# A change to a kernel

A Trainium2 kernel in raw Bass. Each change is traced through the code before it is run; then its result is given, and at the end why.

## The inputs

From the reference program:

~~~python
kernel_name = 'mk_sandwich_d2_jaxref_r8_48b1c0'
~~~

The reference program's inputs, by name, type and shape:

~~~text
L0_attn_x: float32 [2, 1024, 128]
L0_attn_mem: float32 [64, 128]
L0_attn_wq: float32 [128, 128]
L0_attn_wk: float32 [128, 128]
L0_attn_wv: float32 [128, 128]
L0_attn_wo: float32 [128, 128]
L0_attn_w1: float32 [512, 128]
L0_attn_b1: float32 [512]
L0_attn_w2: float32 [128, 512]
L0_attn_b2: float32 [128]
L0_attn_lin1: float32 [128, 128]
L0_attn_lin2: float32 [128, 128]
L0_attn_alpha: float32 []
L0_attn_theta: float32 []
L0_ffn_router_w: float32 [8, 128]
L0_ffn_Wg: float32 [8, 352, 128]
L0_ffn_Wu: float32 [8, 352, 128]
L0_ffn_Wd: float32 [8, 128, 352]
L1_attn_Wd_q_w: float32 [128, 64]
L1_attn_Wd_q_b: float32 [64]
L1_attn_Wu_q_w: float32 [64, 128]
L1_attn_Wu_q_b: float32 [128]
L1_attn_Wq_r_w: float32 [64, 128]
L1_attn_Wq_r_b: float32 [128]
L1_attn_Wk_r_w: float32 [128, 128]
L1_attn_Wk_r_b: float32 [128]
L1_attn_Wd_kv_w: float32 [128, 64]
L1_attn_Wd_kv_b: float32 [64]
L1_attn_Wu_k_w: float32 [64, 128]
L1_attn_Wu_k_b: float32 [128]
L1_attn_Wu_v_w: float32 [64, 128]
L1_attn_Wu_v_b: float32 [128]
L1_attn_Wo_w: float32 [128, 128]
L1_attn_Wo_b: float32 [128]
L1_ffn_W_r: float32 [128, 128]
L1_ffn_W_k: float32 [128, 128]
L1_ffn_W_v: float32 [128, 128]
L1_ffn_mu_r: float32 [128]
L1_ffn_mu_k: float32 [128]
~~~

## The kernel

This version passes the check below. Parts that the changes do not touch are left out, as marked.

~~~python
from contextlib import ExitStack
import numpy as np
import concourse.bass as bass
from concourse import mybir
F32 = mybir.dt.float32
BF16 = mybir.dt.bfloat16
U32 = mybir.dt.uint32
ALU = mybir.AluOpType
ACT = mybir.ActivationFunctionType
AX = mybir.AxisListType
P = 128
B, S, D = 2, 1024, 128
# ... lines 13 to 16 left out
TOK = B * S
TT = TOK // P
# ... lines 19 to 21 left out
KW = P + WIN
PADC = P * (T0 + 1)
E, TOPK, I = 8, 2, 352
# ... lines 25 to 30 stand in the diff
          ("w1T", HID), ("w2", HID), ("w2T", HID)]
PACK_B = [("lin1T", D), ("lin2T", D), ("routerT", E), ("expert_no", E),
          ("WgT", E * I), ("WuT", E * I), ("WdT", E * I // P * D)]
PACK_C = [("Wdown", D), ("Wuq", D), ("Wqr", D), ("Wqr_sw", D), ("Wuk", D), ("Wkr", D), ("Wkr_sw", D), ("Wuv", D),
# ... lines 35 to 43 left out
class Count:
    def __init__(self, sem):
        self.sem, self.n = sem, 0
    def add(self, ins):
        self.n += 1
        ins.then_inc(self.sem, 1)
        return self.n
def build(nc, packA, packB, packC, x_in, mem, out):
# ... lines 52 to 55 left out
    with ctx:
        def sb(name, shape, dt=F32, c=ctx):
            return c.enter_context(nc.sbuf_tensor(name, shape, dt))
        def sem(name):
            return ctx.enter_context(nc.semaphore(name))
# ... lines 61 to 63 left out
        def w(name):
            for off, t in held:
                if name in off:
                    a, n = off[name]
                    return t[:, a:a + n]
        ident = w("ident")
        idb = sb("idb", [P, P], BF16)
        X = sb("X", [P, TT, D])
        Y = sb("Y", [P, TT, D])
        stats, mv = sb("y_stats", [P, TT, 6]), sb("y_mv", [P, TT, 2])
        epsc = sb("epsc", [P, 1])
        ps = ctx.enter_context(nc.psum_tensor("ps", [P, 8, NB], F32))
        loaded_a, loaded_b, loaded_c, loaded_x = sem("loaded_a"), sem("loaded_b"), sem("loaded_c"), sem("loaded_x")
        y_summed, y_stats_done = sem("y_summed"), sem("y_stats_done")
        norm_sems = {n: sem("rn_" + n) for n in NORM_SEMS}
        def y_statistics(k):
            return RowStatistics(stats, mv, y_summed, y_stats_done, TT * k)
        first_layer(nc, sem, w, ident, idb, ps, X, Y, y_statistics(0), epsc, WA, WB, packA, packB, x_in, mem,
                    loaded_a, loaded_b, loaded_x)
# ... lines 83 to 95 stand in the diff
    for t in range(tiles):
        dve.wait_ge(chain.sem, last - tiles + 1 + t)
        n = chain.add(dve.bn_aggr(mv[:, t, :], stats[:, t, :]))
    return n
class RowStatistics:
    def __init__(self, stats, mv, summed, done, base):
        self.stats, self.mv, self.summed, self.done, self.base = stats, mv, summed, done, base
# ... lines 103 to 106 left out
    def results(self, dve, j):
        for t in range(4 * j, 4 * j + 4):
            dve.wait_ge(self.summed, self.base + t + 1)
            dve.bn_aggr(self.mv[:, t, :], self.stats[:, t, :]).then_inc(self.done, 1)
    def block(self, dve, src, j):
        self.sums(dve, src, j)
        self.results(dve, j)
    def wait_all(self, dve):
# ... lines 115 to 225 stand in the diff
    with ExitStack() as c0:
        def sb(name, shape, dt=F32):
            return c0.enter_context(nc.sbuf_tensor(name, shape, dt))
# ... lines 229 to 233 left out
        with ExitStack() as c:
            def sbi(name, shape, dt=F32):
                return c.enter_context(nc.sbuf_tensor(name, shape, dt))
            XR = sbi("XR", [P, T0, D])
            XN = sbi("XN", [P, T0, D])
# ... lines 239 to 243 left out
            stats, mv = sbi("stats", [P, T0, 6]), sbi("mv", [P, T0, 2])
            std, rstd = sbi("std", [P, T0, 1]), sbi("rstd", [P, T0, 1])
# ... lines 246 to 249 left out
            mem_in, dve_done, var_ready, std_ready = (sem("mem_in"), sem("l0_dve_done"), sem("l0_var_ready"),
                                                      sem("l0_std_ready"))
            x_padded = sem("x_padded")
            xn_ready, turned, xt_ready = sem("l0_xn_ready"), sem("l0_turned"), sem("l0_xt_ready")
# ... lines 254 to 261 left out
                def _(sp):
                    sp.dma_start(XR[NPM:P, 0, :], x_in[0:NPM, :]).then_inc(loaded_x, 16)
                    sp.dma_start(XR[:, 1:8, :], x_in[NPM:NPM + 7 * P, :].rearrange("(t p) d -> p t d", p=P)).then_inc(loaded_x, 16)
                    sp.dma_start(XR[0:NPM, 8, :], x_in[S - NPM:S, :]).then_inc(loaded_x, 16)
                    sp.dma_start(XR[:, 9:T0, :], x_in[S:TOK, :].rearrange("(t p) d -> p t d", p=P)).then_inc(loaded_x, 16)
                    for t, a, b in OWN:
                        sp.dma_start(XR[a:b, t, :], mem).then_inc(loaded_x, 16)
                        sp.dma_start(XN[a:b, t, :], mem).then_inc(mem_in, 16)
                    sp.dma_start(X[:, :, :], x_in.rearrange("(t p) d -> p t d", p=P)).then_inc(x_in_ready, 16)
                    sp.dma_start(WB[:, :], packB).then_inc(loaded_b, 16)
# ... lines 272 to 284 left out
                    def then(ins):
                        pool.wait_ge(cast, casts.add(ins))
# ... lines 287 to 380 left out
                    def turn(j):
                        if j >= 2:
                            pe.wait_ge(xt_ready, j - 1)
                        for t in range(4 * j, min(4 * j + 4, T0)):
                            pe.wait_ge(xn_ready, t + 1)
                            ins = pe.transpose(ps[:, j % 2, P * (t % 4):P * (t % 4 + 1)], XN[:, t, :], ident)
                        ins.then_inc(turned, 1)
# ... lines 388 to 423 left out
            SB = (0, 1)
# ... lines 425 to 595 left out
                def _(pool):
                    for g in range(T0):
                        if g:
                            pool.wait_ge(q["sums_done"], 2 * g)
                        pool.wait_ge(q["err_ready"], g + 1)
                        pool.tensor_tensor(errsum[:, :], errsum[:, :], err[:, :], ALU.add).then_inc(q["sums_done"], 1)
                        pool.wait_ge(q["dz_ready"], g + 1)
                        pool.tensor_tensor(dzsum[:, :], dzsum[:, :], dz[:, :], ALU.add).then_inc(q["sums_done"], 1)
        updated_mlp(nc, sem, w, ident, ps, XT, OT, dzsum, errsum, G1, G2, Y, y_stat, loaded_b)
def updated_mlp(nc, sem, w, ident, ps, XT, OT, dzsum, errsum, G1, G2, Y, y_stat, loaded_b):
    with ExitStack() as c:
        def sb(name, shape, dt=F32):
            return c.enter_context(nc.sbuf_tensor("um_" + name, shape, dt))
# ... lines 609 to 617 left out
        dve_done, bsum_ready, g2t_ready, g2s_ready, new_ready = (sem("um_dve_done"), sem("um_bsum_ready"),
                                                                 sem("um_g2t_ready"), sem("um_g2s_ready"), sem("um_new_ready"))
        z_ready, h_ready, swa_psum, swa_ready, mem_psum, mem_ready = (sem("um_z_ready"), sem("um_h_ready"), sem("um_swa_psum"),
                                                                      sem("um_swa_ready"), sem("um_mem_psum"), sem("um_mem_ready"))
        g_psum, tanh_ready, mg_ready, turned, y_ready = (sem("um_g_psum"), sem("um_tanh_ready"), sem("um_mg_ready"),
                                                         sem("um_turned"), sem("um_y_ready"))
        a_done = sem("um_a_done")
        NJ = TOK // NB
        cols = [SM * (j // 2) + NPM + NB * (j % 2) for j in range(NJ)]
        with nc.Block() as block:
# ... lines 628 to 722 left out
            def _(act):
                def y_of(j):
                    act.wait_ge(turned, j + 1)
                    act.activation(Y[:, 4 * j:4 * j + 4, :], ps[:, 6, :].rearrange("p (t d) -> p t d", d=D), ACT.Copy,
                                   scale=0.5).then_inc(y_ready, 1)
                act.wait_ge(new_ready, 4)
                for j in range(NJ):
# ... lines 730 to 742 left out
                    act.activation(t1[:, :], ps[:, 6, :], ACT.Tanh, scale=0.5).then_inc(tanh_ready, 1)
                    act.wait_ge(g_psum, 2 * j + 2)
                    act.activation(t2[:, :], ps[:, 7, :], ACT.Tanh, scale=0.5).then_inc(tanh_ready, 1)
                y_of(NJ - 1)
                act.wait_ge(y_ready, NJ)
def wait(eng, sem, value):
# ... lines 749 to 801 stand in the diff
        comb = nc.dram_tensor("comb", [NJ, E, 4, P], F32, kind="Internal").ap()
        sg, cw, h = sb("sg", [P, 2, NB]), sb("cw", [P, 2, NB]), sb("h", [P, 2, NB])
        yT = sb("yT", [P, NB])
        ct_psum, ct_out, comb_out, cb_ready, gu_ready, silu_ready, cw_ready, mixed, h_ready, down_done, yt_out, turned, y_out = (
            sem("ex_" + n) for n in ("ct_psum ct_out comb_out cb_ready gu_ready silu_ready cw_ready mixed h_ready down_done yt_out "
                                     "turned y_out").split())
        GB, UB, YB, TB = 0, 2, 6, 7
# ... lines 809 to 821 left out
            return NC * i + (ch - 4 if ch >= 4 else ch - 2 if ch < 2 else ch - 4) + 1
# ... lines 823 to 829 stand in the diff
                    wait(pe, silu_ready, n - 1)
# ... lines 831 to 839 left out
                def turn(i):
                    wait(pe, yt_out, i + 1)
                    if isinstance(i, int) and i == 0:
                        pe.wait_ge(ct_out, 1)
                    wait(pe, y_out, i)
                    for n in range(4):
                        ins = pe.transpose(ps[:, TB, P * n:P * (n + 1)], yT[:, P * n:P * (n + 1)], ident)
                    ins.then_inc(turned, 1)
# ... lines 848 to 853 stand in the diff
                            down(i - 1, NC + ch - 2)
                        if ch == 3 and not first:
                            turn(i - 1)
# ... lines 857 to 861 left out
                    down(NJ - 1, ch)
# ... lines 863 to 868 stand in the diff
                    wait(act, down_done, NC * (i + 1))
                    wait(act, turned, i)
                    act.activation(yT[:, :], ps[:, YB, :], ACT.Copy).then_inc(yt_out, 1)
                def y_of(i):
                    wait(act, turned, i + 1)
# ... lines 874 to 888 left out
                sum_out(NJ - 1)
# ... lines 890 to 895 stand in the diff
                        e, _ = owners(ch)
                        wait(pool, silu_ready, n + 1)
                        wait(pool, cb_ready, 16 * (E * i + e + 1))
                        wait(pool, h_ready, n - 1)
                        pool.tensor_tensor(cw[:, ch % 2, :], sg[:, ch % 2, :], CB[:, e, :], ALU.mult).then_inc(cw_ready, 1)
                body(0)
                with pool.Fori(1, NJ) as i:
# ... lines 903 to 908 stand in the diff
                        _, rest = owners(ch)
                        wait(dve, cw_ready, n + 1)
                        if rest:
                            e, a, b = rest
                            wait(dve, silu_ready, n + 1)
                            wait(dve, cb_ready, 16 * (E * i + e + 1))
# ... lines 915 to 930 left out
                y_stat.block(dve, Y, NJ - 1)
# ... lines 932 to 937 stand in the diff
                sp.wait_ge(comb_out, 16 * NJ)
                def body(i):
                    for e in range(E):
                        wait(sp, cb_ready, 16 * (E * i + e))
                        wait(sp, h_ready, NC * (i - 1) + last_chunk(e) + 1)
                        src = comb[bass.ds(i, 1), e, :, :].rearrange("o t p -> (o t p)")
                        sp.dma_start(CB[:, e, :], src.partition_broadcast(P)).then_inc(cb_ready, 16)
# ... lines 945 to 951 stand in the diff
    NR, MR = 9 * DH1, 96
    KR = MR + 3
    NQ = 3
    with ExitStack() as c0:
        def sb(name, shape, dt=F32):
            return c0.enter_context(nc.sbuf_tensor("sa_" + name, shape, dt))
        VA = sb("VA", [P, NG, KC, 4, DH1 + 1])
        ATT = sb("ATT", [P, B, KC, 4, 4 * DH1])
# ... lines 960 to 965 stand in the diff
        stacked, st_ready, zeroed = sem("sa_stacked"), sem("sm_st_ready"), sem("sm_zeroed")
        NSTACK = 2 * 3
        IT = 4 * KC + 4
        def stack_rows(pool, n):
            for k, (dst, a, b, value) in enumerate(((QS, 64, MR, 0.0), (KS, 64, MR, 0.0), (KS, MR, KR, 1.0))):
                pool.wait_ge(rows_set, 1 + 3 * n + k)
                pool.memset(dst[a:b, n, :, :], value).then_inc(rows_set, 1)
        def stack(sp, g):
            wait(sp, stacked, 16 * NSTACK * g)
            if not (isinstance(g, int) and g < NQ):
                sp.wait_ge(st_ready, 2 * (IT * (g - NQ + 1) + 3))
            for i in range(3):
                rows = slice(3 * DH1 * i, 3 * DH1 * (i + 1))
                q_i = parts_q[i, bass.ds(DH1 * g, DH1), :].unsqueeze(0).to_broadcast([3, DH1, 4 * S])
                for dst, src in ((QS, q_i), (KS, parts_k[:, bass.ds(DH1 * g, DH1), :])):
                    sp.dma_start(dst[rows, bass.ds(g % NQ, 1), :, :].rearrange("r o h n -> r (o h n)"), src).then_inc(stacked, 16)
# ... lines 982 to 991 stand in the diff
                sem("sp_" + n) for n in "qk_ready first_part rest_ready second_part split".split())
            NJ = TOK // NB
# ... lines 994 to 999 stand in the diff
                    pool.memset(VG[:, :, :, :], 0.0).then_inc(zeroed, 1)
                    pool.memset(MS[:, :, :, :], 0.0).then_inc(zeroed, 1)
                    pool.wait_ge(zeroed, 2)
                @block.tensor
                def _(pe):
                    def down(j):
# ... lines 1006 to 1012 stand in the diff
# ... lines 1013 to 1027 left out
                def _(act):
                    def compressed(j):
# ... lines 1030 to 1036 stand in the diff
                        for k in range(2):
# ... lines 1038 to 1040 left out
                            act.activation(SPL[:, j % 2, k, 0, :], qk[:, u % 2, :], ACT.Copy).then_inc(first_part, 1)
                            act.wait_ge(rest_ready, u + 1)
                            act.activation(SPL[:, j % 2, k, 1, :], rest[:, u % 2, :], ACT.Copy).then_inc(second_part, 1)
                @block.vector
                def _(dve):
                    chain = Count(dve_done)
                    def third_part(u):
# ... lines 1048 to 1053 stand in the diff
                        cos, sin = w("cos")[:, pos], w("sin")[:, pos]
                        for k, (bank, psum, read, bs) in enumerate((((1, 2, 3), q_psum, q_read, ("b_uq", "b_qr", "b_qr_sw")),
# ... lines 1056 to 1076 left out
                        for n in range(4):
                            ins = dve.tensor_tensor(VA[:, 4 * b:4 * b + 4, kc + n, :, 0:DH1],
# ... lines 1079 to 1087 left out
                def _(sp):
                    for j in range(NJ):
                        b, pos = j // 2, slice(NB * (j % 2), NB * (j % 2 + 1))
                        for k, parts in enumerate((parts_q, parts_k)):
                            sp.wait_ge(split, 2 * j + k + 1)
                            dst = parts[:, D // 4 * b:D // 4 * (b + 1), :].rearrange("i r (h n) -> (r h) i n", h=4)
                            sp.dma_start(dst[:, :, pos], SPL[:, j % 2, k, :, :]).then_inc(parts_out[j % 2], 16)
                        if j == 1:
                            sp.wait_ge(parts_out[0], 16 * 2)
                            sp.wait_ge(parts_out[1], 16 * 2)
# ... lines 1098 to 1104 stand in the diff
        (st_used, pv_done, s_ready, smax_done, ms_ready, vg_ready, ou_ready, turned, small_done,
         rd_ready) = (sem("sm_" + n) for n in
                              "st_used pv_done s_ready smax_done ms_ready vg_ready ou_ready turned small_done rd_ready".split())
# ... lines 1108 to 1139 left out
        with nc.Block() as block:
            @block.sync
            def _(sp):
                for k in range(2):
                    sp.wait_ge(parts_out[k], 16 * TOK // NB)
                for g in range(1, NQ):
                    sp.wait_ge(rows_set, 1 + 3 * (g + 1))
                    stack(sp, g)
                with sp.Fori(NQ, NG) as g:
                    stack(sp, g)
            @block.gpsimd
            def _(pool):
                def values(g):
                    wait(pool, pv_done, SLOTS * g)
                    pool.tensor_copy(VG[:, :, :, 0:DH1 + 1],
                                     VA[:, bass.ds(g, 1), :, :, :].rearrange("p o k h d -> p (o k) h d")).then_inc(vg_ready, 1)
                values(0)
                pool.wait_ge(vg_ready, 1)
                for n in range(1, NQ):
                    stack_rows(pool, n)
                pool.wait_ge(rows_set, 1 + 3 * NQ)
                with pool.Fori(1, NG) as g:
                    values(g)
# ... lines 1163 to 1202 left out
                def turn(g, n):
                    wait(pe, ou_ready, 2 * g + n + 1)
                    for qt in range(4):
                        ins = pe.transpose(ps[:, PV + n, P * qt:P * (qt + 1)], OU[:, NB * n + P * qt:NB * n + P * (qt + 1)], ident)
                    ins.then_inc(turned, 1)
# ... lines 1208 to 1238 left out
            def _(act):
# ... lines 1240 to 1247 left out
                def body(g, first, last):
                    s = 0
                    for k, (kind, kc, h) in enumerate(items(last)):
# ... lines 1251 to 1254 left out
                        for n in range(2):
                            act.wait_ge(st_ready, at + n)
                            wait(act, pv_done, SLOTS * g + 4 * (kc - 2) + 2 * (n + 1))
                            act.activation(PR[:, kc % 2, h, NB * n:NB * (n + 1)], ps[:, ST + n, :], ACT.Exp,
                                           scale=SCALE).then_inc(st_used, 1)
# ... lines 1260 to 1271 left out
            def _(dve):
# ... lines 1273 to 1278 left out
                def split_maxima(g, h):
                    par, base = h % 2, 4 * (4 * g + h)
# ... lines 1281 to 1316 left out
                body(NG - 1, False, True)
# ... lines 1318 to 1324 stand in the diff
            def _(pe):
                for j in range(TT // 4):
# ... lines 1327 to 1337 left out
            def _(act):
                for j in range(TT // 4):
                    act.wait_ge(t_ready, j + 1)
                    wait(act, o_ready, j - 1)
                    act.activation(attT[:, j % 2, :, :], ps[:, j % 2, :].rearrange("p (t d) -> p t d", d=P), ACT.Copy).then_inc(t_out, 1)
            @block.vector
            def _(dve):
                for j in range(TT // 4):
                    dve.wait_ge(o_ready, j + 1)
                    dve.tensor_tensor(Y[:, 4 * j:4 * j + 4, :], ps[:, 2 + j % 2, :].rearrange("p (t d) -> p t d", d=D),
                                      w("b_o_row").unsqueeze(1).to_broadcast([P, 4, D]), ALU.add).then_inc(y_ready, 1)
# ... lines 1349 to 1359 stand in the diff
        r, kr, ka, o = sb("r", [P, 2, NB]), sb("kr", [P, 2, NB]), sb("ka", [P, 2, NB]), sb("o", [P, 2, NB])
        one_minus, shifted, zero, mixed = sem("cm_one_minus"), sem("cm_shifted"), sem("cm_zero"), sem("cm_mixed")
        rk_ready, r_out, k_out, ka_ready, v_ready, o_ready, turned, y_ready = (
            sem("cm_" + n) for n in "rk_ready r_out k_out ka_ready v_ready o_ready turned y_ready".split())
        with nc.Block() as block:
            @block.vector
            def _(dve):
                dve.tensor_scalar(om[:, 0:1], w("mu_r"), -1.0, 1.0, ALU.mult, ALU.add).then_inc(one_minus, 1)
                dve.tensor_scalar(om[:, 1:2], w("mu_k"), -1.0, 1.0, ALU.mult, ALU.add).then_inc(one_minus, 1)
                dve.wait_ge(zero, 4)
                def mix(j):
                    cols = slice(NB * j, NB * (j + 1))
                    for n, (mu, p, x) in enumerate((("mu_r", pr, xr), ("mu_k", pk, xk))):
# ... lines 1373 to 1378 stand in the diff
                    dve.wait_ge(k_out, j + 1)
                    wait(dve, v_ready, j - 1)
                    dve.tensor_tensor(ka[:, j % 2, :], kr[:, j % 2, :], kr[:, j % 2, :], ALU.mult).then_inc(ka_ready, 1)
# ... lines 1382 to 1385 left out
                    wait(dve, turned, j - 1)
                    dve.tensor_tensor(o[:, j % 2, :], r[:, j % 2, :], ps[:, 4 + j % 2, :], ALU.mult).then_inc(o_ready, 1)
                    if j >= 2:
                        dve.wait_ge(y_ready, j - 1)
                        y_stat.block(dve, Y, j - 2)
# ... lines 1391 to 1402 stand in the diff
                    pe.wait_ge(mixed, 2 * (j + 1))
                    wait(pe, r_out, j - 1)
# ... lines 1405 to 1410 stand in the diff
                    wait(pe, y_ready, j - 1)
                    for n in range(4):
                        ins = pe.transpose(ps[:, 6 + j % 2, P * n:P * (n + 1)], o[:, j % 2, P * n:P * (n + 1)], ident)
                    ins.then_inc(turned, 1)
                for j in range(NJ):
# ... lines 1416 to 1420 left out
                    if j:
                        turn(j - 1)
                turn(NJ - 1)
            @block.scalar
# ... lines 1425 to 1430 stand in the diff
                def y_of(j):
                    act.wait_ge(turned, j + 1)
# ... lines 1433 to 1440 stand in the diff
                    act.activation(kr[:, j % 2, :], ps[:, 2 + j % 2, :], ACT.Relu).then_inc(k_out, 1)
                    wait(act, o_ready, j - 1)
                    act.activation(r[:, j % 2, :], ps[:, j % 2, :], ACT.Sigmoid).then_inc(r_out, 1)
                    if j + 2 < NJ:
                        shift(j + 2)
# ... lines 1446 to 1452 stand in the diff
        a = np.asarray(parts[name])
# ... lines 1454 to 1457 left out
def _layout(x):
    def col(v):
        return np.asarray(v).reshape(-1, 1)
    def rows(v, n=P):
# ... lines 1462 to 1495 left out
    cc = {
# ... lines 1497 to 1527 left out
~~~

## The check

Each version is built for the chip and then run in the instruction-level simulator with its race detector on. The run must end, and the outputs must be finite and agree with the reference within bounds. A version can fail by a data race, a semaphore race, a deadlock, NaN or inf, wrong values, a read of memory that it has not written, or a refusal by the build. The simulator fills memory that was never written with NaN and refuses most reads of bytes that still belong to an earlier tile.

## Change 1, to the kernel above

~~~diff
--- before.py
+++ after.py
@@ -25,6 +25,7 @@
 NH1, DH1 = 16, 8
 DC = 64
 NB = 512
+NJT = TOK // NB
 EPS = 1e-5
 PACK_A = [("woT", D), ("wqT", D), ("wkT", D), ("wvT", D), ("ident", P), ("headmask", NH0), ("b1row", HID),
           ("b2row", D), ("alpha", 1), ("theta", 1), ("b1col", HC), ("b2col", 1), ("ones", 1), ("masks", 3 * KW), ("ones3", P),
@@ -83,13 +84,11 @@
         WC = sb("WC", [P, nC])
         held.append((offC, WC))
         XNT = sb("XNT", [P, TOK])
-        residual_norm(nc, norm_sems, ident, ps, X, Y, mv, XNT, epsc, 0)
-        experts(nc, sem, w, ident, ps, XNT, Y, y_statistics(1), loaded_b, WC, packC, loaded_c)
-        residual_norm(nc, norm_sems, ident, ps, X, Y, mv, XNT, epsc, 1)
-        second_attention(nc, sem, w, ident, idb, ps, XNT, Y, y_statistics(2), loaded_c)
-        residual_norm(nc, norm_sems, ident, ps, X, Y, mv, XNT, epsc, 2)
-        channel_mix(nc, sem, w, ident, ps, XNT, Y, y_statistics(3))
-        residual_norm(nc, norm_sems, ident, ps, X, Y, mv, None, epsc, 3, out)
+        def norm(number, c, banks, out=None):
+            return ResidualNorm(nc, c, norm_sems, ident, ps, X, Y, y_statistics(number), XNT, epsc, number, banks, out)
+        experts(nc, sem, w, ident, ps, XNT, Y, norm, y_statistics(1), loaded_b, WC, packC, loaded_c)
+        second_attention(nc, sem, w, ident, idb, ps, XNT, Y, norm, y_statistics(2), loaded_c)
+        channel_mix(nc, sem, w, ident, ps, XNT, Y, norm, y_statistics(3), out)
 def norm_statistics(dve, chain, src, tiles, stats, mv):
     for t in range(tiles):
         last = chain.add(dve.bn_stats(stats[:, t, :], src[:, t, :]))
@@ -115,111 +114,122 @@
         dve.wait_ge(self.done, self.base + TT)
 NORM_SEMS = {"std_ready": TT // 4, "factors": TT // 2, "std2_ready": TT // 4, "factors2": TT // 2, "xp_ready": TT, "x_summed": TT, "x_stats": TT,
              "x_ready": TT // 4, "xn_ready": TT - 4, "xn_last": 4, "turned": TT // 4, "evac": TT // 4, "stored": 0}
-def residual_norm(nc, sems, ident, ps, X, Y, mv, XNT, epsc, number, out=None):
-    NJ = TT // 4
-    with ExitStack() as c:
+class ResidualNorm:
+    def __init__(self, nc, c, sems, ident, ps, X, Y, y_stat, XNT, epsc, number, banks, out=None):
         def sb(name, shape, dt=F32):
             return c.enter_context(nc.sbuf_tensor("r%d_" % number + name, shape, dt))
-        std, rstd, shift = sb("std", [P, TT, 1]), sb("rstd", [P, TT, 1]), sb("shift", [P, TT, 1])
-        stats2, mv2 = sb("stats2", [P, TT, 6]), sb("mv2", [P, TT, 2])
-        std2, rstd2, shift2 = sb("std2", [P, TT, 1]), sb("rstd2", [P, TT, 1]), sb("shift2", [P, TT, 1])
-        XP = sb("XP", [P, TT, D])
-        XN = sb("XN", [P, TT, D])
-        def at_least(eng, name, value):
-            eng.wait_ge(sems[name], NORM_SEMS[name] * number + value)
-        block = c.enter_context(nc.Block())
-        four = [slice(4 * j, 4 * j + 4) for j in range(NJ)]
-        @block.vector
-        def _(dve):
-            own = RowStatistics(stats2, mv2, sems["x_summed"], sems["x_stats"], TT * number)
-            def factors(j, src, std, rstd, shift, deviation, ready):
-                at_least(dve, deviation, j + 1)
-                dve.reciprocal(rstd[:, four[j], :], std[:, four[j], :]).then_inc(sems[ready], 1)
-                at_least(dve, ready, 2 * j + 1)
-                dve.scalar_tensor_tensor(out=shift[:, four[j], :], in0=src[:, four[j], 0:1], scalar=-1.0, in1=rstd[:, four[j], :],
-                                         op0=ALU.mult, op1=ALU.mult).then_inc(sems[ready], 1)
-            def factors_y(j):
-                factors(j, mv, std, rstd, shift, "std_ready", "factors")
-            def sum_x(j):
-                for t in range(4 * j, 4 * j + 4):
-                    dve.scalar_tensor_tensor(out=XP[:, t, :], in0=Y[:, t, :], scalar=rstd[:, t, :], in1=X[:, t, :],
-                                             op0=ALU.mult, op1=ALU.add).then_inc(sems["xp_ready"], 1)
-                at_least(dve, "xp_ready", 4 * j + 4)
-                own.block(dve, XP, j)
-            def factors_x(j):
-                factors(j, mv2, std2, rstd2, shift2, "std2_ready", "factors2")
-            for j in range(NJ):
-                factors_y(j)
-            for j in range(NJ):
-                if out is None:
-                    sum_x(j)
-                    if j:
-                        factors_x(j - 1)
-                else:
-                    at_least(dve, "xp_ready", 4 * j + 4)
-                    dve.tensor_tensor(X[:, four[j], :], X[:, four[j], :], XP[:, four[j], :], ALU.add).then_inc(sems["x_ready"], 1)
-            if out is None:
-                factors_x(NJ - 1)
-                at_least(dve, "factors2", 2 * NJ)
-                for t in range(4 * (NJ - 1), TT):
-                    dve.tensor_scalar(XN[:, t, :], XP[:, t, :], rstd2[:, t, :], shift2[:, t, :], ALU.mult,
-                                      ALU.add).then_inc(sems["xn_last"], 1)
-        @block.scalar
-        def _(act):
-            def scaled(dst, src, scale, bias, ready):
-                for t in range(4 * j, 4 * j + 4):
-                    act.activation(dst[:, t, :], src[:, t, :], ACT.Identity, bias=bias[:, t, :], scale=scale[:, t, :]).then_inc(sems[ready], 1)
-            for j in range(NJ):
-                act.activation(std[:, four[j], :], mv[:, four[j], 1:2], ACT.Sqrt, bias=epsc[:, :]).then_inc(sems["std_ready"], 1)
-            if out is not None:
-                for j in range(NJ):
-                    at_least(act, "factors", 2 * j + 2)
-                    scaled(XP, Y, rstd, shift, "xp_ready")
+        self.sems, self.ident, self.ps, self.X, self.Y, self.XNT, self.epsc = sems, ident, ps, X, Y, XNT, epsc
+        self.number, self.banks, self.out, self.y_stat, self.mv = number, banks, out, y_stat, y_stat.mv
+        self.std, self.rstd, self.shift = sb("std", [P, TT, 1]), sb("rstd", [P, TT, 1]), sb("shift", [P, TT, 1])
+        self.XP = sb("XP", [P, TT, D])
+        if out is None:
+            self.mv2 = sb("mv2", [P, TT, 2])
+            self.own = RowStatistics(sb("stats2", [P, TT, 6]), self.mv2, sems["x_summed"], sems["x_stats"], TT * number)
+            self.std2, self.rstd2, self.shift2 = sb("std2", [P, TT, 1]), sb("rstd2", [P, TT, 1]), sb("shift2", [P, TT, 1])
+            self.XN = sb("XN", [P, TT, D])
+    def at_least(self, eng, name, value):
+        eng.wait_ge(self.sems[name], NORM_SEMS[name] * self.number + value)
+    def factors(self, dve, j, src, std, rstd, shift, deviation, ready):
+        g = slice(4 * j, 4 * j + 4)
+        self.at_least(dve, deviation, j + 1)
+        dve.reciprocal(rstd[:, g, :], std[:, g, :]).then_inc(self.sems[ready], 1)
+        self.at_least(dve, ready, 2 * j + 1)
+        dve.scalar_tensor_tensor(out=shift[:, g, :], in0=src[:, g, 0:1], scalar=-1.0, in1=rstd[:, g, :],
+                                 op0=ALU.mult, op1=ALU.mult).then_inc(self.sems[ready], 1)
+    def factors_y(self, dve, j):
+        self.factors(dve, j, self.mv, self.std, self.rstd, self.shift, "std_ready", "factors")
+    def factors_x(self, dve, j):
+        self.factors(dve, j, self.mv2, self.std2, self.rstd2, self.shift2, "std2_ready", "factors2")
+    def sum_x(self, dve, j):
+        for t in range(4 * j, 4 * j + 4):
+            dve.scalar_tensor_tensor(out=self.XP[:, t, :], in0=self.Y[:, t, :], scalar=self.rstd[:, t, :], in1=self.X[:, t, :],
+                                     op0=ALU.mult, op1=ALU.add).then_inc(self.sems["xp_ready"], 1)
+        self.at_least(dve, "xp_ready", 4 * j + 4)
+        self.own.block(dve, self.XP, j)
+    def vector(self, dve):
+        for j in range(NJT):
+            self.factors_y(dve, j)
+        for j in range(NJT):
+            self.sum_x(dve, j)
+            if j:
+                self.factors_x(dve, j - 1)
+        self.factors_x(dve, NJT - 1)
+        self.at_least(dve, "factors2", 2 * NJT)
+        for t in range(TT - 4, TT):
+            dve.tensor_scalar(self.XN[:, t, :], self.XP[:, t, :], self.rstd2[:, t, :], self.shift2[:, t, :], ALU.mult,
+                              ALU.add).then_inc(self.sems["xn_last"], 1)
+    def deviation_y(self, act, j):
+        g = slice(4 * j, 4 * j + 4)
+        act.wait_ge(self.y_stat.done, self.y_stat.base + 4 * j + 4)
+        act.activation(self.std[:, g, :], self.mv[:, g, 1:2], ACT.Sqrt, bias=self.epsc[:, :]).then_inc(self.sems["std_ready"], 1)
+    def deviation_x(self, act, j):
+        g = slice(4 * j, 4 * j + 4)
+        self.at_least(act, "x_stats", 4 * j + 4)
+        act.activation(self.std2[:, g, :], self.mv2[:, g, 1:2], ACT.Sqrt, bias=self.epsc[:, :]).then_inc(self.sems["std2_ready"], 1)
+    def scaled(self, act, j, dst, src, scale, bias, ready):
+        for t in range(4 * j, 4 * j + 4):
+            act.activation(dst[:, t, :], src[:, t, :], ACT.Identity, bias=bias[:, t, :], scale=scale[:, t, :]).then_inc(self.sems[ready], 1)
+    def xnt_of(self, act, j):
+        self.at_least(act, "turned", j + 1)
+        act.activation(self.XNT[:, NB * j:NB * (j + 1)], self.ps[:, self.banks[j], :], ACT.Copy).then_inc(self.sems["evac"], 1)
+    def scalar(self, act, after):
+        for j in range(NJT):
+            self.deviation_y(act, j)
+        self.deviation_x(act, 0)
+        for j in range(NJT):
+            if j + 1 < NJT:
+                self.deviation_x(act, j + 1)
+                self.at_least(act, "factors2", 2 * j + 2)
+                self.scaled(act, j, self.XN, self.XP, self.rstd2, self.shift2, "xn_ready")
+            if j:
+                self.xnt_of(act, j - 1)
+                after(j - 1)
+        self.xnt_of(act, NJT - 1)
+        after(NJT - 1)
+    def gpsimd(self, pool):
+        for j in range(NJT):
+            g = slice(4 * j, 4 * j + 4)
+            self.at_least(pool, "factors", 2 * j + 2)
+            self.at_least(pool, "xp_ready", 4 * j + 4)
+            pool.tensor_tensor(self.X[:, g, :], self.XP[:, g, :], self.shift[:, g, :].to_broadcast([P, 4, D]),
+                               ALU.add).then_inc(self.sems["x_ready"], 1)
+        self.at_least(pool, "x_ready", NJT)
+    def turn(self, pe, j):
+        for n in range(4):
+            t = 4 * j + n
+            if j < NJT - 1:
+                self.at_least(pe, "xn_ready", t + 1)
             else:
-                def deviation(j):
-                    at_least(act, "x_stats", 4 * j + 4)
-                    act.activation(std2[:, four[j], :], mv2[:, four[j], 1:2], ACT.Sqrt, bias=epsc[:, :]).then_inc(sems["std2_ready"], 1)
-                deviation(0)
-                for j in range(NJ):
-                    if j + 1 < NJ:
-                        deviation(j + 1)
-                    if j + 1 < NJ:
-                        at_least(act, "factors2", 2 * j + 2)
-                        scaled(XN, XP, rstd2, shift2, "xn_ready")
-                    if j:
-                        at_least(act, "turned", j)
-                        act.activation(XNT[:, NB * (j - 1):NB * j], ps[:, j - 1, :], ACT.Copy).then_inc(sems["evac"], 1)
-                at_least(act, "turned", NJ)
-                act.activation(XNT[:, NB * (NJ - 1):NB * NJ], ps[:, NJ - 1, :], ACT.Copy).then_inc(sems["evac"], 1)
-                at_least(act, "evac", NJ)
-        @block.gpsimd
-        def _(pool):
-            if out is None:
-                for j in range(NJ):
-                    at_least(pool, "factors", 2 * j + 2)
-                    at_least(pool, "xp_ready", 4 * j + 4)
-                    pool.tensor_tensor(X[:, four[j], :], XP[:, four[j], :], shift[:, four[j], :].to_broadcast([P, 4, D]),
-                                       ALU.add).then_inc(sems["x_ready"], 1)
-                at_least(pool, "x_ready", NJ)
-        @block.tensor
-        def _(pe):
-            if out is None:
-                for t in range(TT):
-                    if t < TT - 4:
-                        at_least(pe, "xn_ready", t + 1)
-                    else:
-                        at_least(pe, "xn_last", t + 1 - (TT - 4))
-                    ins = pe.transpose(ps[:, t // 4, P * (t % 4):P * (t % 4 + 1)], XN[:, t, :], ident)
-                    if t % 4 == 3:
-                        ins.then_inc(sems["turned"], 1)
-        @block.sync
-        def _(sp):
-            if out is not None:
-                rows = out.rearrange("(t p) d -> p t d", p=P)
-                for j in range(NJ):
-                    at_least(sp, "x_ready", j + 1)
-                    sp.dma_start(rows[:, four[j], :], X[:, four[j], :]).then_inc(sems["stored"], 16)
-                at_least(sp, "stored", 16 * NJ)
+                self.at_least(pe, "xn_last", n + 1)
+            ins = pe.transpose(self.ps[:, self.banks[j], P * n:P * (n + 1)], self.XN[:, t, :], self.ident)
+        ins.then_inc(self.sems["turned"], 1)
+    def last_scalar(self, act):
+        for j in range(NJT):
+            self.deviation_y(act, j)
+        for j in range(NJT // 2):
+            self.at_least(act, "factors", 2 * j + 2)
+            self.scaled(act, j, self.XP, self.Y, self.rstd, self.shift, "xp_ready")
+    def last_vector(self, dve):
+        for j in range(NJT):
+            self.factors_y(dve, j)
+        for j in range(NJT // 2):
+            for t in range(TT // 2 + 4 * j, TT // 2 + 4 * j + 4):
+                self.at_least(dve, "factors", 2 * (t // 4) + 2)
+                dve.tensor_scalar(self.XP[:, t, :], self.Y[:, t, :], self.rstd[:, t, :], self.shift[:, t, :], ALU.mult,
+                                  ALU.add).then_inc(self.sems["xn_ready"], 1)
+            self.last_sum(dve, j, "xp_ready", 4 * j + 4)
+        for j in range(NJT // 2):
+            self.last_sum(dve, NJT // 2 + j, "xn_ready", 4 * j + 4)
+    def last_sum(self, dve, j, name, count):
+        g = slice(4 * j, 4 * j + 4)
+        self.at_least(dve, name, count)
+        dve.tensor_tensor(self.X[:, g, :], self.X[:, g, :], self.XP[:, g, :], ALU.add).then_inc(self.sems["x_ready"], 1)
+    def store(self, sp):
+        rows = self.out.rearrange("(t p) d -> p t d", p=P)
+        for j in range(NJT):
+            self.at_least(sp, "x_ready", j + 1)
+            sp.dma_start(rows[:, 4 * j:4 * j + 4, :], self.X[:, 4 * j:4 * j + 4, :]).then_inc(self.sems["stored"], 16)
+        self.at_least(sp, "stored", 16 * NJT)
 def first_layer(nc, sem, w, ident, idb, ps, X, Y, y_stat, epsc, WA, WB, packA, packB, x_in, mem,
                 loaded_a, loaded_b, loaded_x):
     SCALE = 1.0 / float(np.sqrt(DH0).astype(np.float32))
@@ -749,53 +759,17 @@
     if isinstance(value, int) and value <= 0:
         return
     eng.wait_ge(sem, value)
-def experts(nc, sem, w, ident, ps, XNT, Y, y_stat, loaded_b, WC, packC, loaded_c):
+def experts(nc, sem, w, ident, ps, XNT, Y, norm, y_stat, loaded_b, WC, packC, loaded_c):
     with ExitStack() as c:
         def sb(name, shape, dt=F32):
             return c.enter_context(nc.sbuf_tensor("ex_" + name, shape, dt))
+        n0 = norm(0, c, (0, 1, 2, 3))
+        comb_ready = sem("ex_comb_ready")
         L, M8, I8 = sb("L", [P, TT, E]), sb("M8", [P, TT, 8]), sb("I8", [P, TT, 8], U32)
         IF = sb("IF", [P, TT, 2])
         dd, ee, dn, w1, w2 = (sb(n, [P, TT, 1]) for n in ("dd", "ee", "dn", "w1", "w2"))
         c1, c2, C1, C2, COMB = (sb(n, [P, TT, E]) for n in ("c1", "c2", "C1", "C2", "COMB"))
         dve_done, logits_ready, d_ready, e_ready = sem("ex_dve_done"), sem("ex_logits_ready"), sem("ex_d_ready"), sem("ex_e_ready")
-        with nc.Block() as block:
-            @block.sync
-            def _(sp):
-                sp.dma_start(WC[:, :], packC).then_inc(loaded_c, 16)
-            @block.tensor
-            def _(pe):
-                pe.wait_ge(loaded_b, 16)
-                for t in range(TT):
-                    ins = pe.matmul(ps[:, 0, E * t:E * (t + 1)], XNT[:, P * t:P * (t + 1)], w("routerT"), start=True, stop=True)
-                ins.then_inc(logits_ready, 1)
-            @block.scalar
-            def _(act):
-                act.wait_ge(d_ready, 1)
-                act.activation(ee[:, :, :], dd[:, :, :], ACT.Exp).then_inc(e_ready, 1)
-            @block.vector
-            def _(dve):
-                chain = Count(dve_done)
-                def then(ins):
-                    dve.wait_ge(dve_done, chain.add(ins))
-                dve.wait_ge(logits_ready, 1)
-                then(dve.tensor_copy(L[:, :, :], ps[:, 0, 0:TT * E].rearrange("p (t e) -> p t e", e=E)))
-                for t in range(TT):
-                    n = chain.add(dve.max(M8[:, t, :], L[:, t, :]))
-                dve.wait_ge(dve_done, n)
-                for t in range(TT):
-                    n = chain.add(dve.max_index(I8[:, t, :], M8[:, t, :], L[:, t, :]))
-                then(dve.tensor_tensor(dd[:, :, :], M8[:, :, 1:2], M8[:, :, 0:1], ALU.subtract))
-                dve.nop().then_inc(d_ready, 1)
-                dve.wait_ge(e_ready, 1)
-                then(dve.tensor_scalar(dn[:, :, :], ee[:, :, :], 1.0, None, ALU.add))
-                then(dve.reciprocal(w1[:, :, :], dn[:, :, :]))
-                then(dve.tensor_tensor(w2[:, :, :], ee[:, :, :], w1[:, :, :], ALU.mult))
-                then(dve.tensor_copy(IF[:, :, :], I8[:, :, 0:2]))
-                no = w("expert_no").unsqueeze(1).to_broadcast([P, TT, E])
-                for k, (cc, CC, ww) in enumerate(((c1, C1, w1), (c2, C2, w2))):
-                    then(dve.tensor_tensor(cc[:, :, :], IF[:, :, k:k + 1].to_broadcast([P, TT, E]), no, ALU.is_equal))
-                    then(dve.tensor_tensor(CC[:, :, :], cc[:, :, :], ww[:, :, :].to_broadcast([P, TT, E]), ALU.mult))
-                then(dve.tensor_tensor(COMB[:, :, :], C1[:, :, :], C2[:, :, :], ALU.add))
         NJ, NC = TOK // NB, E * I // P
         combT = sb("combT", [P, P])
         CB = sb("CB", [P, E, NB])
@@ -823,7 +797,18 @@
         with nc.Block() as block:
             @block.tensor
             def _(pe):
-                pe.transpose(ps[:, TB, 0:P], COMB[:, :, :].rearrange("p t e -> p (t e)"), ident).then_inc(ct_psum, 1)
+                def logits(j):
+                    n0.at_least(pe, "evac", j + 1)
+                    for t in range(4 * j, 4 * j + 4):
+                        ins = pe.matmul(ps[:, TB, E * t:E * (t + 1)], XNT[:, P * t:P * (t + 1)], w("routerT"), start=True, stop=True)
+                    if j == NJT - 1:
+                        ins.then_inc(logits_ready, 1)
+                pe.wait_ge(loaded_b, 16)
+                for j in range(NJT):
+                    n0.turn(pe, j)
+                    if j:
+                        logits(j - 1)
+                logits(NJT - 1)
                 def gate_up(i, ch):
                     n = NC * i + ch
                     x = XNT[:, bass.ds(NB * i, NB)]
@@ -848,6 +833,9 @@
                 def body(i, first):
                     for ch in range(NC):
                         gate_up(i, ch)
+                        if ch == 1 and first:
+                            pe.wait_ge(comb_ready, 1)
+                            pe.transpose(ps[:, TB, 0:P], COMB[:, :, :].rearrange("p t e -> p (t e)"), ident).then_inc(ct_psum, 1)
                         if ch >= 2:
                             down(i, ch - 2)
                         elif not first:
@@ -863,6 +851,9 @@
                 turn(NJ - 1)
             @block.scalar
             def _(act):
+                n0.scalar(act, lambda j: None)
+                act.wait_ge(d_ready, 1)
+                act.activation(ee[:, :, :], dd[:, :, :], ACT.Exp).then_inc(e_ready, 1)
                 act.wait_ge(ct_psum, 1)
                 act.activation(combT[:, :], ps[:, TB, 0:P], ACT.Copy).then_inc(ct_out, 1)
                 def sum_out(i):
@@ -890,6 +881,7 @@
                 y_of(NJ - 1)
             @block.gpsimd
             def _(pool):
+                n0.gpsimd(pool)
                 def body(i):
                     for ch in range(NC):
                         n = NC * i + ch
@@ -903,6 +895,30 @@
                     body(i)
             @block.vector
             def _(dve):
+                n0.vector(dve)
+                chain = Count(dve_done)
+                def then(ins):
+                    dve.wait_ge(dve_done, chain.add(ins))
+                dve.wait_ge(logits_ready, 1)
+                then(dve.tensor_copy(L[:, :, :], ps[:, TB, 0:TT * E].rearrange("p (t e) -> p t e", e=E)))
+                for t in range(TT):
+                    n = chain.add(dve.max(M8[:, t, :], L[:, t, :]))
+                dve.wait_ge(dve_done, n)
+                for t in range(TT):
+                    n = chain.add(dve.max_index(I8[:, t, :], M8[:, t, :], L[:, t, :]))
+                then(dve.tensor_tensor(dd[:, :, :], M8[:, :, 1:2], M8[:, :, 0:1], ALU.subtract))
+                dve.nop().then_inc(d_ready, 1)
+                dve.wait_ge(e_ready, 1)
+                then(dve.tensor_scalar(dn[:, :, :], ee[:, :, :], 1.0, None, ALU.add))
+                then(dve.reciprocal(w1[:, :, :], dn[:, :, :]))
+                then(dve.tensor_tensor(w2[:, :, :], ee[:, :, :], w1[:, :, :], ALU.mult))
+                then(dve.tensor_copy(IF[:, :, :], I8[:, :, 0:2]))
+                no = w("expert_no").unsqueeze(1).to_broadcast([P, TT, E])
+                for k, (cc, CC, ww) in enumerate(((c1, C1, w1), (c2, C2, w2))):
+                    then(dve.tensor_tensor(cc[:, :, :], IF[:, :, k:k + 1].to_broadcast([P, TT, E]), no, ALU.is_equal))
+                    then(dve.tensor_tensor(CC[:, :, :], cc[:, :, :], ww[:, :, :].to_broadcast([P, TT, E]), ALU.mult))
+                then(dve.tensor_tensor(COMB[:, :, :], C1[:, :, :], C2[:, :, :], ALU.add))
+                dve.nop().then_inc(comb_ready, 1)
                 def body(i, first, last):
                     for ch in range(NC):
                         n = NC * i + ch
@@ -932,6 +948,7 @@
                 y_stat.wait_all(dve)
             @block.sync
             def _(sp):
+                sp.dma_start(WC[:, :], packC).then_inc(loaded_c, 16)
                 sp.wait_ge(ct_out, 1)
                 for j in range(NJ):
                     sp.dma_start(comb[j, :, :, :].rearrange("e t p -> t e p"), combT[4 * E * j:4 * E * (j + 1), :]).then_inc(comb_out, 16)
@@ -945,7 +962,7 @@
                 for i in range(NJ):
                     body(i)
                 sp.wait_ge(cb_ready, 16 * E * NJ)
-def second_attention(nc, sem, w, ident, idb, ps, XNT, Y, y_stat, loaded_c):
+def second_attention(nc, sem, w, ident, idb, ps, XNT, Y, norm, y_stat, loaded_c):
     NG = B * NH1 // 4
     KC = S // P
     SCALE = 1.0 / float(np.sqrt(np.float32(NH1 + DC + DC)))
@@ -960,6 +977,7 @@
         parts_q = nc.dram_tensor("parts_q", [3, NG * DH1, 4 * S], BF16, kind="Internal").ap()
         parts_k = nc.dram_tensor("parts_k", [3, NG * DH1, 4 * S], BF16, kind="Internal").ap()
         QS, KS = sb("QS", [P, NQ, 4, S], BF16), sb("KS", [P, NQ, 4, S], BF16)
+        SPL = sb("SPL", [P, 2, 2, 3, NB], BF16)
         rows_set, parts_out = sem("sa_rows_set"), (sem("sa_parts_out0"), sem("sa_parts_out1"))
         VG = sb("VG", [P, KC, 4, 32])
         MS = sb("MS", [P, 2, KC, KR], BF16)
@@ -982,10 +1000,10 @@
         with ExitStack() as c:
             def sbi(name, shape, dt=F32):
                 return c.enter_context(nc.sbuf_tensor("sp_" + name, shape, dt))
+            n1 = norm(1, c, (7, 6, 5, 4))
             CT = sbi("CT", [P, 2, NB])
             r1, r2, r3 = (sbi(n, [P, NB]) for n in ("r1", "r2", "r3"))
             qk, rest = sbi("qk", [P, 2, NB]), sbi("rest", [P, 2, NB])
-            SPL = sbi("SPL", [P, 2, 2, 3, NB], BF16)
             ct_psum, ct_ready, q_psum, k_psum, v_psum, q_read, k_read, v_read, dve_done = (
                 sem("sp_" + n) for n in "ct_psum ct_ready q_psum k_psum v_psum q_read k_read v_read dve_done".split())
             qk_ready, first_part, rest_ready, second_part, split = (
@@ -994,6 +1012,7 @@
             with nc.Block() as block:
                 @block.gpsimd
                 def _(pool):
+                    n1.gpsimd(pool)
                     pool.memset(VA[:, :, :, :, DH1:DH1 + 1], 1.0).then_inc(rows_set, 1)
                     stack_rows(pool, 0)
                     pool.wait_ge(rows_set, 4)
@@ -1006,7 +1025,13 @@
                         wait(pe, ct_ready, j)
                         pe.matmul(ps[:, 0, :], w("Wdown"), XNT[:, NB * j:NB * (j + 1)], start=True, stop=True).then_inc(ct_psum, 1)
                     pe.wait_ge(loaded_c, 16)
+                    n1.turn(pe, 0)
+                    n1.turn(pe, 1)
+                    n1.at_least(pe, "evac", 1)
                     down(0)
+                    n1.turn(pe, 2)
+                    n1.turn(pe, 3)
+                    n1.at_least(pe, "evac", NJT)
                     for j in range(NJ):
                         x, ct = XNT[:, NB * j:NB * (j + 1)], CT[:, j % 2, :]
                         if j + 1 < NJ:
@@ -1030,7 +1055,7 @@
                         act.wait_ge(ct_psum, j + 1)
                         wait(act, v_psum, j - 1)
                         act.activation(CT[:, j % 2, :], ps[:, 0, :], ACT.Identity, bias=w("b_down")).then_inc(ct_ready, 1)
-                    compressed(0)
+                    n1.scalar(act, lambda j: compressed(0) if j == 1 else None)
                     for j in range(NJ):
                         if j + 1 < NJ:
                             compressed(j + 1)
@@ -1048,6 +1073,7 @@
                         dve.wait_ge(second_part, u + 1)
                         dve.tensor_tensor(SPL[:, (u // 2) % 2, u % 2, 2, :], rest[:, u % 2, :], SPL[:, (u // 2) % 2, u % 2, 1, :],
                                           ALU.subtract).then_inc(split, 1)
+                    n1.vector(dve)
                     dve.wait_ge(rows_set, 1)
                     for j in range(NJ):
                         pos = slice(NB * (j % 2), NB * (j % 2 + 1))
@@ -1098,7 +1124,7 @@
                             sp.wait_ge(rows_set, 1 + 3)
                             stack(sp, 0)
         PR = sb("PR", [P, 2, 4, S])
-        OU = sb("OU", [P, S])
+        OU = XNT[:, 0:S]
         MX = sb("MX", [P, 4, KC, 2])
         NM, R1, R2 = sb("NM", [P, KC]), sb("R1", [P, KC]), sb("R2", [P, KC])
         RD = sb("RD", [P, KC, 4])
@@ -1318,7 +1344,7 @@
                 for n in range(2):
                     divide(NG - 1, n)
                 dve.wait_ge(rd_ready, 4 * NG)
-        attT = sb("attT", [P, 2, 4, P])
+        attT = XNT[:, S:2 * S].rearrange("p (j t d) -> p j t d", j=2, d=P)
         t_ready, t_out, o_ready, y_ready = sem("so_t_ready"), sem("so_t_out"), sem("so_o_ready"), sem("so_y_ready")
         with nc.Block() as block:
             @block.tensor
@@ -1349,11 +1375,13 @@
                     dve.wait_ge(y_ready, j + 1)
                     y_stat.block(dve, Y, j)
                 y_stat.wait_all(dve)
-def channel_mix(nc, sem, w, ident, ps, XNT, Y, y_stat):
+def channel_mix(nc, sem, w, ident, ps, XNT, Y, norm, y_stat, out):
     NJ = TOK // NB
     with ExitStack() as c:
         def sb(name, shape, dt=F32):
             return c.enter_context(nc.sbuf_tensor("cm_" + name, shape, dt))
+        n2 = norm(2, c, (4, 5, 6, 7))
+        n3 = norm(3, c, None, out)
         om = sb("om", [P, 2])
         pr, pk = sb("pr", [P, TOK]), sb("pk", [P, TOK])
         xr, xk = sb("xr", [P, TOK]), sb("xk", [P, TOK])
@@ -1373,6 +1401,7 @@
                         dve.wait_ge(shifted, 2 * j + n + 1)
                         dve.scalar_tensor_tensor(out=x[:, cols], in0=XNT[:, cols], scalar=w(mu), in1=p[:, cols],
                                                  op0=ALU.mult, op1=ALU.add).then_inc(mixed, 1)
+                n2.vector(dve)
                 mix(0)
                 mix(1)
                 for j in range(NJ):
@@ -1391,12 +1420,13 @@
                 for j in (NJ - 2, NJ - 1):
                     dve.wait_ge(y_ready, j + 1)
                     y_stat.block(dve, Y, j)
-                y_stat.wait_all(dve)
+                n3.last_vector(dve)
             @block.gpsimd
             def _(pool):
                 for b in range(B):
                     for dst in (pr, pk):
                         pool.memset(dst[:, S * b:S * b + 1], 0.0).then_inc(zero, 1)
+                n2.gpsimd(pool)
             @block.tensor
             def _(pe):
                 def rk(j):
@@ -1405,6 +1435,8 @@
                     wait(pe, k_out, j - 1)
                     pe.matmul(ps[:, j % 2, :], w("W_rT"), xr[:, NB * j:NB * (j + 1)], start=True, stop=True)
                     pe.matmul(ps[:, 2 + j % 2, :], w("W_kT"), xk[:, NB * j:NB * (j + 1)], start=True, stop=True).then_inc(rk_ready, 1)
+                for j in range(NJT):
+                    n2.turn(pe, j)
                 rk(0)
                 def turn(j):
                     pe.wait_ge(o_ready, j + 1)
@@ -1425,6 +1457,7 @@
             def _(act):
                 def shift(j):
                     first = 1 if j % (S // NB) == 0 else 0
+                    n2.at_least(act, "evac", j + 1)
                     for n, dst in enumerate((pr, pk)):
                         act.activation(dst[:, NB * j + first:NB * (j + 1)], XNT[:, NB * j + first - 1:NB * (j + 1) - 1], ACT.Copy,
                                        scale=om[:, n:n + 1]).then_inc(shifted, 1)
@@ -1433,8 +1466,7 @@
                     act.activation(Y[:, 4 * j:4 * j + 4, :], ps[:, 6 + j % 2, :].rearrange("p (t d) -> p t d", d=D),
                                    ACT.Copy).then_inc(y_ready, 1)
                 act.wait_ge(one_minus, 2)
-                shift(0)
-                shift(1)
+                n2.scalar(act, lambda j: shift(j) if j < 2 else None)
                 for j in range(NJ):
                     act.wait_ge(rk_ready, j + 1)
                     wait(act, ka_ready, j - 1)
@@ -1446,7 +1478,10 @@
                     if j:
                         y_of(j - 1)
                 y_of(NJ - 1)
-                act.wait_ge(y_ready, NJ)
+                n3.last_scalar(act)
+            @block.sync
+            def _(sp):
+                n3.store(sp)
 def _packed(pack, parts):
     cols = []
     for name, n in pack:
~~~

### Trace

1. Hunks in order.
 - `NJT = TOK // NB` = 4.
 - Top level: the four `residual_norm` calls go. `norm(number, c, banks, out)` is passed into `experts`, `second_attention` and `channel_mix`.
 - `residual_norm`, with its own Block, becomes class `ResidualNorm`, with methods per engine. Its semaphores are still the shared `norm_sems`, based at `NORM_SEMS[name] * number`.
 - `experts`: `n0` on banks 0-3; router logits move to bank TB=7; its first Block is merged into the second; `comb_ready` is new; the `packC` DMA moves.
 - `second_attention`: `n1` on banks 7,6,5,4; `SPL` goes to the outer scope; `OU` and `attT` become views of `XNT`.
 - `channel_mix`: `n2` on banks 4-7; `n3` with `out`; a sync program is added; `shift` waits on `evac`; `y_stat.wait_all` and the last `y_ready` wait go.

2. Counts, per norm: `factors` 8, `xp_ready` 16, `xn_ready` 12, `xn_last` 4, `x_ready` 4, `evac` 4. For number 3 the bases are `factors` 24, `xp_ready` 48, `xn_ready` 36, `x_ready` 12. `last_scalar` makes 8 `xp_ready` increments for tiles 0-7, and `last_sum` waits 52 and 56. `last_vector` makes 8 `xn_ready` increments for tiles 8-15, with waits 40 and 44. The values agree. `stored` ends at 64, the final wait.

3. Do `vector` and `scalar` order their own data? For j=0, ACT waits `y_stat.done` ≥ base+4 and writes `std`. DVE waits `std_ready`, writes `rstd`, waits `factors` 1 and writes `shift`. Before `sum_x(3)` the wait for `factors` 7 has passed, so every `rstd` is complete. `sum_x` waits `xp_ready` 4j+4 before its statistics. `factors_x` waits `std2_ready`, which follows ACT's wait on `x_stats`. The last four XN tiles wait `factors2` 8. Closed.

4. `experts`, PE. `turn(0)` writes bank 0; `turn(1)` bank 1; then `logits(0)` waits `evac` 1, and so on to `logits(3)`, which waits `evac` 4. Could `gate_up(0, 0)` write a bank (GB=0 on, UB=2 on) that ACT still reads? `n0.at_least(pe, "evac", j + 1)` with j=3 comes first on PE, so all four banks are evacuated. Logits go to bank 7, columns 0-127, each with start and stop, so cleared written-bits spoil no accumulation. The last matmul signals `logits_ready`; the Trainium skill's TensorE page states that matmuls complete in program order.

5. Is there a deadlock around `comb_ready`? PE issues `gate_up` 0 and 1, whose `silu_ready` thresholds n-1 are at most 0 and are skipped by `wait`. Then it waits for `comb_ready`. DVE needs `logits_ready` (already sent) and `e_ready`. ACT sends `e_ready` before its `ct_psum` wait. No cycle. The transpose into bank 7 follows DVE's completed read of the logits through `comb_ready`, because each `then` waits `dve_done` and the `nop` comes after that wait. `expert_no` lies in WB, whose load PE waited for before `logits_ready`. Closed.

6. `X` after norm 0: Pool writes `X[:, g, :]` and then waits its own `x_ready` 4 in the `experts` Block. The next reader, `n1.sum_x` on DVE, is in another Block, so the Block boundary lies between. The same separates n1 from n2.

7. `second_attention`, PE: turn 0 to bank 7, turn 1 to bank 6, `evac` 1, `down(0)` to bank 0, turn 2 to bank 5, turn 3 to bank 4, `evac` 4. ACT: `xnt_of(0)` runs in trip j=1. `after(1)` in trip j=2 runs `compressed(0)`, which waits `ct_psum` 1. `down(0)` needs only `evac` 1, already sent. PE then goes on to turn 2, whose XN tiles ACT scaled before `xnt_of(1)`. No cycle. Q, K and V matmuls start after `evac` 4.

8. Views: `OU = XNT[:, 0:S]` is 1024 columns; `attT` is 2·4·128 = 1024 columns from S to 2S, disjoint. XNT's last matmul readers are in the earlier Block, and n2 rewrites XNT in a later one. `SPL` in the outer scope keeps its bytes from being reused under its DMAs. Exact space cannot be added up, as declarations such as the pack widths' parts are left out.

9. `channel_mix`, first half. ACT: `shift(0)` waits `evac` 9 (base 8+1) after `xnt_of(0)`; `shift(1)` reads from column 511, covered by `evac` 10. `mix(j)` follows `shifted`. `turn(0)` writes bank 6, read earlier by `xnt_of(2)`. It waits `o_ready`, which depends on ACT's `r`, issued after all four `xnt_of`; the skill's PSUM page gives ScalarE a strict FIFO queue. Closed.

10. `channel_mix`, n3's statistics. `deviation_y` waits `y_stat.done` ≥ 48+4j+4, and DVE increments that only after `y_ready`, so the removed final waits are covered for Y and mv. `scaled` for XP waits `factors` 24+2j+2.

11. `channel_mix`, X. n2 and n3 now share one Block. Writer on Pool, in `n2.gpsimd(pool)`: `pool.tensor_tensor(self.X[:, g, :], self.XP[:, g, :], ...).then_inc(self.sems["x_ready"], 1)`, taking `x_ready` from 8 to 12. Reader and writer on DVE, in `n3.last_sum`: `dve.tensor_tensor(self.X[:, g, :], self.X[:, g, :], self.XP[:, g, :], ALU.add)`. What orders them? `last_sum(0)` waits only `xp_ready` 52, sent by ACT in `last_scalar`. That chain leads back to `factors`, `std_ready`, `y_stat.done`, `y_ready`, PE `turned` and DVE `o_ready`. None contains an event that Pool sends after its X write. Pool's only other signal is `zero`, and its four memsets precede `n2.gpsimd`. Pool's own wait for `x_ready` 12 holds back only Pool. DVE's `sum_x` in n2 precedes Pool's write rather than following it. The left-out lines of `channel_mix` are unchanged, and the earlier signature of that function received no `norm_sems`, so they cannot wait on `x_ready`. The old code had a separate Block for norm 3. Nothing orders the Pool write of X[:, 0:4] with the DVE read: a data race, whichever finishes first in time.

12. The same sharing touches the semaphore: SP waits `x_ready` ≥ 13, with Pool's four increments (9 to 12) and DVE's four (13 to 16) unordered. Pool at 11 and DVE at two would meet 13. That is a second fault, but DVE's access to X comes before its first increment.

13. Weighing. Steps 3 to 10 close. Step 11 lacks ordering on every schedule; step 12 follows from the same missing edge and is met after it. The forecast is that the race detector reports `X` between GpSimd in n2 and VectorE in n3, with the semaphore race as the less likely first report.

Verdict before the run: it fails with a data race (chance of passing: 6 in 100).

### Result

The version failed with a data race.

~~~text
RaceCondition: Single-core race (core 0)
READ(X) without proper synchronization with prior op WRITE(X) which is Pool instruction #178, but this READ is only synchronized with Pool instructions through #177.
Prior Instruction I-9195 :  PL TensorTensor wait:S[rn_xp_ready]>=36 out=[dt.float32@X_set:[[2048, 128], [1, 512]]] in=[dt.float32@r2_XP_set:[[2048, 128], [1, 512]], dt.float32@r2_shift_set:[[16, 128], [1, 4], [0, 128]]] op=AluOpType.add  update:S[rn_x_ready]++1
Current Instruction I-9172 : DVE TensorTensor wait:S[rn_xp_ready]>=52 out=[dt.float32@X_set:[[2048, 128], [1, 512]]] in=[dt.float32@X_set:[[2048, 128], [1, 512]], dt.float32@r3_XP_set:[[2048, 128], [1, 512]]] op=AluOpType.add  update:S[rn_x_ready]++1
~~~

## Trying a fix

Step 11 found this: the Pool wait `rn_xp_ready` 36 is 32+4, n2's first write of `X`; the DVE wait 52 is 48+4, `last_sum(0)`. Repair needs DVE to wait `x_ready` 8+4 = 12 first, which also orders step 12's increments.

~~~diff
--- before.py
+++ after.py
@@ -1421,4 +1421,5 @@
                     dve.wait_ge(y_ready, j + 1)
                     y_stat.block(dve, Y, j)
+                n2.at_least(dve, "x_ready", NJT)
                 n3.last_vector(dve)
             @block.gpsimd
~~~

The wait for 12 counts all four Pool increments of n2, so every Pool write of `X` precedes `last_sum`, and the thresholds 13 to 16 of SP are reached by DVE alone. Pool needs only `factors` and `xp_ready` from n2, which DVE sent earlier, so no cycle arises and no space is added. The remaining risk is a fault in the shared Block that this race hid, or one in left-out lines; it looks small. Chance of passing: 91 in 100.

The patched version passed the check.

The run confirms that the wait for 12 closes the reported race and that nothing it hid fails the check; the version was not run on a chip. The patch cures the fault and keeps the shared Block. It gives up one overlap: n3's `factors_y` calls and first XP tiles on DVE also wait for Pool, though only `last_sum` touches `X`. In the printed lines no other Block holds two norms, so the same handover of `X` inside one Block occurs nowhere else in them.

## Why change 1 failed

The deciding rule is that engines are ordered only by semaphores, so a wait that Pool alone holds does not order DVE after Pool's write; the Trainium skill's architecture page calls unsynced concurrent access a real hazard. Before the change each norm had its own Block, and the boundary protected `X`. On a chip the whole channel mix lies between the two accesses, so wrong data is possible but not likely (not run).

The trace in hindsight. Step 11 decided it, with the missing edge named before the run. Recounted: bases 48, 36 and 12, waits 52/56 and 40/44, `evac` 9, column 511 and 11+2 = 13 all hold.

The second fault of step 12, mixed `x_ready` increments before SP's wait for 13, is not shown by the message. The patched version does not have it, since VectorE adds nothing before 12.

Step 4's matmul banks and step 11's remaining `channel_mix` waits rested partly on left-out lines. The passing check settles, as far as the check goes, the doubts of steps 3 to 10, the space left open in step 8 included.

To carry over. When blocks that each held one stage are merged, list at least every buffer that an engine of one stage touches and a different engine (or, off TensorE, the same one) of the next stage touches too, where at least one of the two writes, and every PSUM bank that two engines touch, reads included. For each, find a chain of waits that starts at a signal sent after the first access completes and ends before the second; a direct wait on the first access's semaphore is the shortest such chain.
